# A change to a kernel

A Trainium2 kernel in raw Bass for eight cores. Each change is traced through the code before it is run; then its result is given, and at the end why.

## The inputs

From the reference program:

~~~python
kernel_name = 'mk_xattn_ffn_d2_seqx_r8_9bd6ae'
~~~

The reference program's inputs, by name, type and shape, before any split over the cores:

~~~text
x: float32 [16, 256, 128]
ctx_1024: float32 [16, 1601, 128]
mask_BxSxS2_ik1: int32 [16, 256, 1601]
mask_BxS_ik0: int32 [16, 256]
L0_xattn_Wq: float32 [16, 128, 8]
L0_xattn_bq: float32 [16, 8]
L0_xattn_Wk: float32 [16, 128, 8]
L0_xattn_bk: float32 [16, 8]
L0_xattn_Wv: float32 [16, 128, 8]
L0_xattn_bv: float32 [16, 8]
L0_xattn_Wo: float32 [128, 128]
L0_xattn_bo: float32 [128]
L0_ffn_gate_w: float32 [128, 4]
L0_ffn_gate_b: float32 [4]
L0_ffn_dp_w1: float32 [128, 64]
L0_ffn_dp_b1: float32 [64]
L0_ffn_dp_w2: float32 [64, 1]
L0_ffn_dp_b2: float32 [1]
L0_ffn_ew1: float32 [4, 128, 256]
L0_ffn_eb1: float32 [4, 256]
L0_ffn_ew2: float32 [4, 256, 128]
L0_ffn_eb2: float32 [4, 128]
L1_xattn_Wq: float32 [128, 1024]
L1_xattn_Wkv: float32 [128, 2048]
L1_xattn_Wout: float32 [1024, 128]
L1_xattn_bout: float32 [128]
L1_ffn_Wr: float32 [128, 16]
L1_ffn_Wg: float32 [16, 128, 64]
L1_ffn_Wu: float32 [16, 128, 64]
L1_ffn_Wd: float32 [16, 64, 128]
L1_ffn_Sg: float32 [128, 128]
L1_ffn_Su: float32 [128, 128]
L1_ffn_Sd: float32 [128, 128]
~~~

## The kernel

This version passes the check below. Parts that the changes do not touch are left out, as marked.

~~~python
from contextlib import ExitStack
import numpy as np
import concourse.bass as bass
from concourse import mybir
F32 = mybir.dt.float32
F16 = mybir.dt.float16
BF16 = mybir.dt.bfloat16
I32 = mybir.dt.int32
ALU = mybir.AluOpType
ACT = mybir.ActivationFunctionType
AX = mybir.AxisListType
P = 128
BANK = 512
CORES = 8
MASK_FILL = -1e30
# ... lines 16 to 28 left out
class Jobs:
# ... lines 30 to 36 left out
    def filled(self, job):
        return self.place[job] + 1
# ... lines 39 to 54 left out
def keep_warm(nc, bank, rows, columns, n):
    for _ in range(n):
        nc.tensor.matmul(bank, rows, columns, start=True, stop=True)
class Layernorm:
    def __init__(self, nc, ctx, sh, tag, split, turned=None, xn=None, x16=None):
        self.nc, self.sh, self.split, self.x16, self.whole = nc, sh, split, x16, x16 is None
        TT = sh.TT
# ... lines 62 to 72 left out
        self.s_xn = ctx.enter_context(nc.semaphore(f"{tag}_xn_tiles"))
# ... lines 74 to 78 left out
        nc, sh = self.nc, self.sh
# ... lines 80 to 90 left out
        nc, sh = self.nc, self.sh
# ... lines 92 to 112 left out
def cross_attention_0(nc, sh, a, B, SQ):
    ctx_in, mask_in = a["ctx_1024"], a["mask_BxSxS2_ik1"]
    Wq, bq, Wk, bk, Wv, bv, Wo, bo = (a["L0_xattn_" + n] for n in ("Wq", "bq", "Wk", "bk", "Wv", "bv", "Wo", "bo"))
    SK = ctx_in.shape[1]
    H, D, DK = Wq.shape
    G, HG, CP = 4, 4, 4
    KT = tiles(SK)
    NT = len(KT)
    CH = tiles(SK, BANK)
    NC = len(CH)
    U = G * NT
    UNITS = B * U
    QT = SQ // P
    TT = sh.TT
    assert HG * CP * DK == P and H == G * HG and H * DK == P and QT == 2 and B == 2
    INNER = a["L1_xattn_Wq"].shape[1]
    TB = BANK // P
    SLOTS, SCORES, LAG, PV_LAG, AHEAD = 5, 5, 2, 4, 2
    W = HG * DK
    K0_DIRECT = (0, 1)
    K0_PLACED = tuple((c,) for c in range(len(K0_DIRECT), NC))
    lead_in = [("ctxT", 0, 0), ("kd", 0, 0), ("q", 0, 0), ("mask", 0, 0), ("ctxT", 0, 1)]
# ... lines 135 to 137 left out
    for u, job in ((0, ("kd", 0, 1)), (1, ("mask", 0, 1)), (2, ("v", 0, 0)), (2, ("ctxT", 0, 2)), (3, ("k", 0, 2)),
                   (4, ("v", 0, 1)), (5, ("ctxT", 0, 3)), (5, ("k", 0, 0)), (6, ("mask", 0, 2)), (7, ("k", 0, 3)),
                   (8, ("k", 0, 1)), (9, ("v", 0, 2)), (9, ("q", 0, 1)), (10, ("mask", 0, 3)), (11, ("v", 0, 3))):
# ... lines 141 to 149 left out
    for c in range(NC):
        place(("mask", 1, c), 0, 3 * NT + 4 * c + 7) if c < 2 else place(("mask", 1, c), 1, 4 * c - 5)
        place(("v", 1, c), 0, 3 * NT + 4 * c + 8) if c < 1 else place(("v", 1, c), 1, 4 * c - 4)
    place(("y", 0), 1, PV_LAG + 2)
    order = lead_in + [j for u in range(UNITS) for j in at[u]] + [("y", B - 1)]
    jobs = Jobs([(j, "act" if j[:2] == ("ctxT", 0) and j[2] else "dve") for j in order], 2)
    q_jobs = [j for j in order if j[0] == "q"]
    def early(j):
# ... lines 158 to 165 stand in the diff
            return ctx.enter_context(nc.sbuf_tensor("a0_" + name, shape, dt))
        def ps(name, shape, dt=F32):
            return ctx.enter_context(nc.psum_tensor("a0_" + name, shape, dt))
        def sem(name):
            return ctx.enter_context(nc.semaphore("a0_" + name))
        w_in = sb("w_in", [D, 3, H, DK])
        wq_rows = sb("wq_rows", [D, G, CP, W])
# ... lines 173 to 183 stand in the diff
        ctx_rows = sb("ctx_rows", [P, NT, D])
        ctxT = [sb(f"ctxT{b}", [D, SK]) for b in range(B)]
        mask_i = sb("mask_i", [P, QT, SK], I32)
        fill = sb("fill", [P, QT, SK], BF16)
        fillT = sb("fillT", [P, NT, SQ], BF16)
        k_parts = [sb(f"k_parts{i}", [P, SK], F16) for i in range(2)]
        q_mix = sb("q_mix", [P, SQ], F16)
        k_op = [[sb(f"k_op{b}_{g}", [P, SK], F16) for g in range(G)] for b in range(B)]
        q_op = [[sb(f"q_op{b}_{g}", [P, HG, SQ], F16) for g in range(G)] for b in range(B)]
# ... lines 193 to 196 left out
        e = [sb(f"e{i}", [P, HG, SQ]) for i in range(SLOTS)]
        vn = [sb(f"vn{i}", [P, HG, 32]) for i in range(SLOTS)]
        attn = sb("attn", [P, G, SQ])
        yb = sb("yb", [P, QT, P])
        wq1_in = sb("wq1_in", [D, INNER])
        wkv1_in = sb("wkv1_in", [D, 2 * INNER])
        mask1_i = sb("mask1_i", [P, TT], I32)
        w_e1_in = sb("w_e1_in", list(sh.w_e1[0].shape))
        E0 = sh.b2_rows.shape[1]
# ... lines 206 to 226 stand in the diff
        s_ctx = sem("ctx_rest_in")
        s_mask_head = sem("mask_first_chunk_in")
        s_mask = sem("mask_rest_in")
# ... lines 230 to 236 stand in the diff
        s_fill = sem("fill_chunks")
        s_filled = sem("bank_filled")
        s_emptied = {"dve": sem("bank_emptied_dve"), "act": sem("bank_emptied_act")}
        s_hi = {"act": sem("hi_part_ready_act"), "dve": sem("hi_part_ready_dve")}
        s_k0 = [sem(f"k_placed_group0_{n}") for n in range(len(K0_PLACED))]
        s_k = [sem(f"k_placed_group{g}") for g in range(G)]
# ... lines 243 to 254 left out
        def wait_emptied(eng, job):
            who, count = jobs.emptied(job)
            eng.wait_ge(s_emptied[who], count)
        def wait_hi(eng, job):
            who = "act" if job in hi_by["act"] else "dve"
            eng.wait_ge(s_hi[who], hi_by[who].index(job) + 1)
# ... lines 261 to 279 left out
        def _(sp):
# ... lines 281 to 288 left out
            def load_mask(b, part, s):
                m = mask_in[b].rearrange("(t p) s -> p t s", p=P)
                sp.dma_start(mask_i[:, :, part], m[:, :, part]).then_inc(s, 16)
            def place_k(b, g, s0, r, s, copies=range(CP)):
# ... lines 293 to 313 stand in the diff
                wait_hi(sp, last)
                place_k(0, 0, s0, r, s_k0[n], (0, 2))
                wait_emptied(sp, last)
                place_k(0, 0, s0, r, s_k0[n], (1, 3))
                if n == len(K0_PLACED) - 2:
                    sp.wait_ge(s_filled, jobs.filled(("ctxT", 0, NC - 1)))
# ... lines 320 to 326 left out
            sp.wait_ge(s_fill, NC)
            load_mask(1, slice(0, BANK), s_mask_head)
            load_mask(1, slice(BANK, SK), s_mask)
            with nc.allow_non_contiguous_dma(reason="narrow weights, once"):
                for dst, src in late:
                    sp.dma_start(dst, src).then_inc(s_late, 16)
            wait_emptied(sp, ("k", 1, NC - 1))
            for g in range(1, G):
                sp.wait_ge(s_k[g], 16 * CP)
# ... lines 336 to 344 left out
        def _(pool):
            nc.gpsimd.memset(sh.ident[:, :], 0.0).then_inc(s_id, 1)
            pool.wait_ge(s_id, 1)
            nc.gpsimd.affine_select(out=sh.ident[:, :], in_=sh.ident[:, :], compare_op=ALU.not_equal, fill=1.0,
# ... lines 349 to 362 stand in the diff
            def place_q(job):
                _, b, g = job
                wait_emptied(pool, job)
                for i in range(HG):
                    nc.gpsimd.tensor_scalar(q_op[b][g][:, i, :], q_mix[:, :], head_rows[:, i:i + 1], 1.0,
                                            ALU.mult, ALU.mult).then_inc(s_qop, 1)
            def scaled_v(n):
# ... lines 370 to 378 left out
                nc.gpsimd.tensor_tensor(vn[slot][0:r, :, 0:DK],
                                        v[0:r, t, g * w:(g + 1) * w].rearrange("p (h k) -> p h k", h=HG),
                                        recip[slot][0:r, :].unsqueeze(2).to_broadcast([r, HG, DK]),
                                        ALU.mult).then_inc(s_vn, 1)
            def widen_wo():
                pool.wait_ge(s_wo, 32)
                pool.wait_ge(s_wide, 1)
                for g in range(G):
                    nc.gpsimd.tensor_scalar(wo_wide[:, g, :, 0:DK],
                                            wo_in[:, g * HG * DK:(g + 1) * HG * DK].rearrange("p (h k) -> p h k", h=HG),
                                            1.0, 1.0, ALU.mult, ALU.mult).then_inc(s_wide, 1)
            done = Steps()
            def rounded(dst, src):
                nc.gpsimd.tensor_scalar(dst, src, 1.0, 1.0, ALU.mult, ALU.mult).then_inc(s_prep, 1)
# ... lines 393 to 419 left out
            def scaled(src):
                def write():
                    nc.gpsimd.tensor_scalar(src, src, W_SCALE, 1.0, ALU.mult, ALU.mult).then_inc(s_prep, 1)
# ... lines 423 to 435 left out
            for b in range(B):
                for c in range(NC):
# ... lines 438 to 440 left out
            for pair, src, scale in ((sh.wk1, wkv1_in[:, 0:INNER], True), (sh.wv1, wkv1_in[:, INNER:], False),
                                     (sh.wq1, wq1_in[:, :], True)):
                if scale:
                    preparations.append(scaled(src))
# ... lines 445 to 459 stand in the diff
                if n == NT:
                    widen_wo()
                if n == U:
                    pool.wait_ge(s_late, 16 * len(late))
                    wait_emptied(pool, ("ctxT", B - 1, NC - 1))
# ... lines 465 to 467 left out
        def _(pe):
            def project(b, groups):
                out = bank[jobs.bank(("y", b))]
                for g in groups:
                    pe.wait_ge(s_att, b * G + g + 1)
# ... lines 473 to 477 left out
            def job(j, groups_done=0):
# ... lines 479 to 482 left out
                if j[0] == "ctxT":
                    _, b, c = j
                    pe.wait_ge(*((s_ctx, 16 * CTX_DMAS * (b + 1)) if c else (s_ctx_head, 16 * (b + 1))))
                    for t in range(4 * c, min(4 * c + 4, NT)):
                        r = KT[t][1]
                        mm = nc.tensor.transpose(bk_[:, (t % 4) * P:(t % 4) * P + r], ctx_rows[0:r, t, :],
                                                 sh.ident[0:r, 0:r])
                elif j[0] == "mask":
                    _, b, c = j
                    turned = bk_[:, :].bitcast(BF16)
                    pe.wait_ge(s_fill, b * NC + c + 1)
                    for t in range(4 * c, min(4 * c + 4, NT)):
                        s0, r = KT[t]
                        for q in range(QT):
                            at_ = (t % 4) * SQ + q * P
# ... lines 498 to 504 stand in the diff
                elif j[0] == "kd":
# ... lines 506 to 526 stand in the diff
                                              w_in[:, 2, :, :].rearrange("p h k -> p (h k)"), start=True, stop=True)
                elif j[0] == "wo":
                    pe.wait_ge(s_wide, 1 + G)
                    for g in range(G):
                        mm = nc.tensor.transpose(bk_[:, g * P:(g + 1) * P],
                                                 wo_wide[:, g, :, :].rearrange("p h k -> p (h k)"), sh.ident[:, :])
# ... lines 533 to 536 left out
                mm.then_inc(s_filled, 1)
            def scores(n):
# ... lines 539 to 541 left out
                if t == 0:
                    pe.wait_ge(s_qop, HG * (q_jobs.index(("q", b, g)) + 1))
# ... lines 544 to 546 left out
                elif b == g == 0 and t in [4 * chunks[0] for chunks in K0_PLACED]:
                    pe.wait_ge(s_k0[[4 * chunks[0] for chunks in K0_PLACED].index(t)], 16 * CP)
                elif t == 0:
                    pe.wait_ge(s_k[g], 16 * CP * (b + 1 if g else 1))
                if g == 0 and t % 4 == 0:
                    wait_emptied(pe, ("mask", b, t // 4))
# ... lines 553 to 562 left out
            def pv(n):
# ... lines 564 to 567 left out
                if t == 0 and n:
                    pe.wait_ge(s_att, b * G + g)
                for i in range(HG):
                    mm = nc.tensor.matmul(attn_acc[32 * i:32 * i + 32, g % 2, :], vn[n % SLOTS][0:r, i, :],
                                          e[n % SLOTS][0:r, i, :], start=(t == 0), stop=(t == NT - 1))
# ... lines 573 to 584 stand in the diff
                if n >= AHEAD:
                    scores(n)
                for j in at[n]:
                    job(j)
                if n >= PV_LAG:
                    pv(n - PV_LAG)
            for n in range(UNITS - PV_LAG, UNITS):
                pv(n)
                if n == UNITS - PV_LAG:
                    who, count = jobs.free(("y", B - 1))
                    pe.wait_ge(s_emptied[who], count)
                    wait_emptied(pe, ("wo",))
                    project(B - 1, range(G - 1))
            keep_warm(nc, score[0][:, 0, 0:P], sh.ident_bf[:, :], sh.ident_bf[:, :], 10)
# ... lines 599 to 605 stand in the diff
            if j[0] == "q" and q_jobs.index(j):
                eng.wait_ge(s_qop, HG * q_jobs.index(j))
            if j[0] == "k" and j[1]:
                for s in s_k0 + s_k[1:]:
                    eng.wait_ge(s, 16 * CP)
        @block.scalar
# ... lines 612 to 638 stand in the diff
                                         bias=bias).then_inc(s_hi["act"], 1)
                elif jobs.emptied(j)[0] == "act":
                    s0, r = CH[j[2]]
# ... lines 642 to 649 stand in the diff
                r = KT[n % U % NT][1]
                if n >= SLOTS:
                    act.wait_ge(s_pv, n - SLOTS + 1)
                for i in range(HG):
# ... lines 654 to 656 left out
                    ex = nc.scalar.activation(e[n % SLOTS][0:r, i, :], score[w % SCORES][0:r, i % 2, :], ACT.Exp,
                                              bias=neg_max[n % SLOTS][0:r, i:i + 1],
# ... lines 659 to 662 left out
        @block.vector
        def _(dve):
            dve.wait_ge(s_x, 16)
            for t in range(TT):
# ... lines 667 to 679 stand in the diff
                bk_ = bank[jobs.bank(j)]
                dve.wait_ge(s_filled, jobs.filled(j))
                if j[0] == "ctxT":
                    s0, r = CH[j[2]]
                    ins = nc.vector.tensor_copy(ctxT[j[1]][:, s0:s0 + r], bk_[:, 0:r])
                elif j[0] == "mask":
# ... lines 686 to 689 left out
                    if b:
                        dve.wait_ge(s_score, 2 * ((b - 1) * U + NT * (G - 1) + hi_))
                    ins = nc.vector.tensor_copy(fillT[0:r, lo:hi_, :],
                                                turned[0:r, 0:(hi_ - lo) * SQ].rearrange("p (t q) -> p t q", q=SQ))
                elif j[0] == "v":
                    _, b, c = j
                    lo, hi_ = 4 * c, min(4 * c + 4, NT)
                    r = KT[hi_ - 1][1]
                    if b:
                        dve.wait_ge(s_vn, (b - 1) * U + NT * (G - 1) + hi_)
                    ins = nc.vector.tensor_tensor(v[0:r, lo:hi_, :], bk_[0:r, 0:(hi_ - lo) * P].rearrange("p (t d) -> p t d", d=P),
                                                  bv_all[0:r, :].unsqueeze(1).to_broadcast([r, hi_ - lo, P]), ALU.add)
                elif j[0] == "kd":
                    s0, r = CH[j[2]]
                    dve.wait_ge(s_kd_hi, j[2] + 1)
                    for c in (1, 3):
                        rows = slice(c * W, (c + 1) * W)
                        x = k_op[0][0][rows, s0:s0 + r]
                        ins = nc.vector.scalar_tensor_tensor(out=x, in0=bk_[rows, 0:r], scalar=bk_rep[rows, :], in1=x,
# ... lines 709 to 711 left out
                elif j[0] in "qk":
                    bias, N = bias_of(j)
                    hi = high_part(j)
                    if j in hi_by["dve"]:
                        target_free(dve, j)
                        nc.vector.tensor_scalar(hi, bk_[:, 0:N], bias, None, ALU.add).then_inc(s_hi["dve"], 1)
# ... lines 718 to 755 left out
            def copy_attn(bg):
                b, g = divmod(bg, G)
                dve.wait_ge(s_pv, (bg + 1) * NT)
                if b:
                    dve.wait_ge(s_filled, jobs.filled(("y", b - 1)))
                nc.vector.tensor_copy(attn[:, g, :], attn_acc[:, g % 2, :]).then_inc(s_att, 1)
            dve.wait_ge(s_id, 2)
# ... lines 763 to 772 stand in the diff
                maximum(n)
            for n in range(UNITS):
                if n >= NT and n % NT == PV_LAG:
# ... lines 776 to 783 stand in the diff
                    reciprocal(n - LAG)
            for n in range(UNITS - LAG, UNITS):
                reciprocal(n)
            copy_attn(B * G - 1)
            empty(("y", B - 1))
            dve.wait_ge(s_y, B * (1 + QT))
def moe_ffn_0(nc, sh):
    TT, DH = sh.TT, sh.DH
    D, E, HE = sh.w_e1[0].shape
    HC = HE // P
    N = E * HC
    CH = tiles(sh.ctx16[0][0].shape[1], BANK)
    NC = len(CH)
    assert HC == 2 and TT * P == BANK and TT * (DH + E) <= BANK
    HBANKS, HIDS, YBANKS, VBANKS = 3, 4, 2, 2
    with ExitStack() as ctx:
        def sb(name, shape, dt=F32):
            return ctx.enter_context(nc.sbuf_tensor("f0_" + name, shape, dt))
        def ps(name):
            return ctx.enter_context(nc.psum_tensor("f0_" + name, [P, BANK], F32))
        def sem(name):
            return ctx.enter_context(nc.semaphore("f0_" + name))
# ... lines 806 to 822 left out
        ln = Layernorm(nc, ctx, sh, "ln1", split=True, turned=hbank[HBANKS - 1][:, :])
# ... lines 824 to 842 left out
        def _(pe):
            def project(m):
# ... lines 845 to 909 left out
        def _(act):
            def copy_early(m):
                kind, n = early[m]
                act.wait_ge(s_vfilled, m + 1)
                if kind == "k":
                    s0, r = CH[n]
                    nc.scalar.activation(sh.k[0][0][:, s0:s0 + r], vbank[m % VBANKS][:, 0:r], ACT.Copy,
                                         scale=1.0 / W_SCALE).then_inc(s_khi, 1)
                else:
                    nc.scalar.activation(sh.v[:, n, 0:BANK], vbank[m % VBANKS][:, :], ACT.Copy).then_inc(s_v, 1)
            def rectify(n):
# ... lines 921 to 923 left out
                nc.scalar.activation(hid[n % HIDS][:, :], hbank[n % HBANKS][:, :], ACT.Relu,
                                     bias=sh.b_e1[:, n:n + 1]).then_inc(s_hid, 1)
# ... lines 926 to 1038 left out
def cross_attention_1(nc, sh, a, B, SQ):
    D, INNER = sh.wq1[0].shape
    TT = sh.TT
    DH = sh.DIM_HEAD
    HP = INNER // P
    SK = sh.ctx16[0][0].shape[1]
    KT = tiles(SK)
    NT = len(KT)
    CH = tiles(SK, BANK)
    NC = len(CH)
    QT = SQ // P
    U = HP * QT
    UNITS = B * U
    PAIRS1 = B * HP
    SLOTS, BANKS, QPAIRS = 4, 4, 4
# ... lines 1054 to 1061 left out
    for n, (b, half) in enumerate(((0, 1), (1, 0), (1, 1))):
        for t in range(NT):
            extra[2 + PER * n + PER * t // NT].append(("v", b, half, t))
    for n in range(1, PAIRS1):
        b, p = divmod(n, HP)
        extra[max(0, QT * n - 3)].append(("q", b, p))
        for c in range(NC):
            extra[0 if n == 1 else QT * n - 3 + c // 2].append(("k", b, p, c))
    extra[U + 1].append(("y", 0))
    def step(s):
        first, second = ([("t", s - 1, i, c) for c in range(NC)] if 1 <= s <= UNITS else [] for i in range(2))
        pv = [("pv", s - 2)] if s >= 2 else []
        half = [[("scores", s, k)] if s < UNITS else [] for k in range(2)]
# ... lines 1075 to 1082 stand in the diff
    def emptier(j):
        if j[0] == "t":
            return "dve" if j[2:] in ((0, 3), (1, 0), (1, 2)) else "act"
        return "act" if j[0] in ("k", "pv") else "dve"
    jobs = Jobs([(j, emptier(j)) for j in order], BANKS)
    q_jobs, k_jobs = ([j for j in order if j[0] == kind] for kind in "qk")
    with ExitStack() as ctx:
        def sb(name, shape, dt=F32):
            return ctx.enter_context(nc.sbuf_tensor("a1_" + name, shape, dt))
        def ps(name, shape, dt=F32):
            return ctx.enter_context(nc.psum_tensor("a1_" + name, shape, dt))
        def sem(name):
            return ctx.enter_context(nc.semaphore("a1_" + name))
# ... lines 1096 to 1110 left out
        score = ps("score", [P, NC * BANK])
        bank = [ps(f"bank{i}", [P, BANK]) for i in range(BANKS)]
        x16 = [sh.xnT[:, :].bitcast(F16)[:, i * B * SQ:(i + 1) * B * SQ] for i in range(2)]
        ln = Layernorm(nc, ctx, sh, "ln2", split=True, x16=x16, turned=score[:, 0:BANK],
                       xn=outT[:, 0:TT * P // SQ, :].rearrange("p h q -> p (h q)").rearrange("p (t d) -> p t d", t=TT))
        s_filled = sem("bank_filled")
# ... lines 1117 to 1145 left out
        def _(sp):
            with nc.allow_non_contiguous_dma(reason="narrow weights, once"):
# ... lines 1148 to 1150 left out
                for m, (i, k, n) in enumerate(gu_pieces):
                    if m >= 2:
                        sp.wait_ge(s_split, m - 1)
                    src = a["L1_ffn_" + ("Sg", "Su")[i]]
                    if k < PAIRS:
                        src = a["L1_ffn_" + ("Wg", "Wu")[i]][2 * k:2 * (k + n)].rearrange("e d f -> d e f")
# ... lines 1157 to 1161 left out
        def _(pe):
            def project(b, pairs, out):
# ... lines 1164 to 1170 left out
            def job(j):
                if jobs.free(j):
                    who, count = jobs.free(j)
                    pe.wait_ge(s_emptied[who], count)
                bk_ = bank[jobs.bank(j)]
                if j[0] == "q":
                    _, b, p = j
                    for n, (x, y) in enumerate(PASSES):
                        mm = nc.tensor.matmul(bk_[:, 0:SQ], sh.wq1[x][:, p * P:(p + 1) * P],
                                              x16[y][:, b * SQ:(b + 1) * SQ], start=(n == 0), stop=(n == 2))
                elif j[0] == "k":
                    _, b, p, c = j
                    s0, r = CH[c]
                    for n, (x, y) in enumerate(PASSES):
                        mm = nc.tensor.matmul(bk_[:, 0:r], sh.wk1[x][:, p * P:(p + 1) * P],
                                              sh.ctx16[b][y][:, s0:s0 + r], start=(n == 0), stop=(n == 2))
                elif j[0] == "v":
                    _, b, half, t = j
                    s0, r = KT[t]
                    w = slice(half * BANK, (half + 1) * BANK)
                    for i, (x, y) in enumerate(PASSES):
                        mm = nc.tensor.matmul(bk_[0:r, :], sh.ctx16[b][x][:, s0:s0 + r], sh.wv1[y][:, w],
                                              start=(i == 0), stop=(i == 2))
                elif j[0] == "t":
                    _, d, i, c = j
                    pe.wait_ge(s_norm, 2 * d + i + 1)
                    for t in range(4 * c, min(4 * c + 4, NT)):
                        s0, r = KT[t]
                        mm = nc.tensor.transpose(bk_[0:r, (t % 4) * P:(t % 4 + 1) * P],
                                                 e[(2 * d + i) % SLOTS][:, s0:s0 + r], sh.ident[:, :])
                elif j[0] == "pv":
                    _, d = j
                    b, p, q = unit(d)
                    wait_emptied(pe, ("t", d, 1, NC - 2))
                    wait_emptied(pe, ("t", d, 1, NC - 1))
                    wait_emptied(pe, ("v", b, p // (HP // 2), NT - 1))
                    for t in range(NT):
                        r = KT[t][1]
                        for i in range(2):
                            h = 2 * p + i
                            mm = nc.tensor.matmul(bk_[DH * i:DH * (i + 1), 0:P], v[0:r, t, h * DH:(h + 1) * DH],
                                                  eT[d % 2][i][0:r, t, :], start=(t == 0), stop=(t == NT - 1),
                                                  skip_group_check=True)
                elif j[0] == "y":
                    mm = project(j[1], range(HP), bk_)
                mm.then_inc(s_filled, 1)
            def scores(d, half):
# ... lines 1218 to 1225 left out
                for s0, r in CH[2 * half:2 * half + 2]:
                    for m, (x, y) in enumerate(PASSES):
                        for i in range(2):
                            rows = slice(DH * i, DH * (i + 1))
# ... lines 1230 to 1259 left out
        def _(act):
            ln.scalar(act)
            ln.scalar_out(act)
            def q_high(j):
# ... lines 1264 to 1268 left out
                nc.scalar.activation(qT[0][:, n % QPAIRS, :], bank[jobs.bank(j)][:, 0:SQ], ACT.Copy,
                                     scale=-1.0 / W_SCALE).then_inc(s_qhi, 1)
            def copy_k(j):
# ... lines 1272 to 1275 left out
                nc.scalar.activation(k_in[m % 2][:, 0:r], bank[jobs.bank(j)][:, 0:r], ACT.Copy,
                                     scale=1.0 / W_SCALE).then_inc(s_emptied["act"], 1)
            def copy_turned(j):
# ... lines 1279 to 1281 left out
                dst, src = turned(j)
# ... lines 1283 to 1314 left out
        def _(pool):
            done = Steps()
            def split_k(j):
# ... lines 1318 to 1323 left out
                src = k_in[m % 2][:, 0:r]
# ... lines 1325 to 1328 left out
            def split_gu(m):
                def write():
                    i, k, n = gu_pieces[m]
                    src = w_gu_in[m % 2][:, 0:n, :]
# ... lines 1333 to 1368 left out
        def _(dve):
            def empty(j):
                dve.wait_ge(s_filled, jobs.filled(j))
                bk_ = bank[jobs.bank(j)]
                if j[0] == "y":
                    add_to_resid(j[1], bk_)
                elif j[0] == "q":
                    n = j[1] * HP + j[2]
                    dve.wait_ge(s_qhi, n + 1)
                    hi, lo = (x[:, n % QPAIRS, :] for x in qT)
                    nc.vector.scalar_tensor_tensor(out=lo, in0=bk_[:, 0:SQ], scalar=-1.0 / W_SCALE, in1=hi,
                                                   op0=ALU.mult, op1=ALU.subtract).then_inc(s_emptied["dve"], 1)
                elif j[0] == "v":
                    _, b, half, t = j
                    if b:
                        dve.wait_ge(s_filled, jobs.filled(("pv", U // 2 * (half + 1) - 1)))
                    r = KT[t][1]
                    nc.vector.tensor_copy(v[0:r, t, half * BANK:(half + 1) * BANK], bk_[0:r, :]).then_inc(s_emptied["dve"], 1)
                else:
                    if j[1] >= 2:
                        dve.wait_ge(s_filled, jobs.filled(("pv", j[1] - 2)))
                    dst, src = turned(j)
                    nc.vector.tensor_copy(dst, src).then_inc(s_emptied["dve"], 1)
# ... lines 1392 to 1441 left out
def moe_ffn_1(nc, sh, out):
    TT, E, F = sh.TT, sh.order.shape[1], sh.F
    D = sh.w_gu[0].shape[0]
# ... lines 1445 to 1450 left out
    with ExitStack() as ctx:
        def sb(name, shape, dt=F32):
            return ctx.enter_context(nc.sbuf_tensor("f1_" + name, shape, dt))
        def ps(name):
            return ctx.enter_context(nc.psum_tensor("f1_" + name, [P, BANK], F32))
        def sem(name):
            return ctx.enter_context(nc.semaphore("f1_" + name))
# ... lines 1458 to 1474 left out
        ln = Layernorm(nc, ctx, sh, "ln3", split=True)
# ... lines 1476 to 1492 left out
        block = ctx.enter_context(nc.Block())
        HALF = TT // 2
        def slot(n):
# ... lines 1496 to 1501 stand in the diff
            for n in range(N - LAST):
                pool.wait_ge(s_hi, n + 1)
                hi, lo = hid[n % HIDS]
# ... lines 1505 to 1514 left out
        def _(pe):
            def gate_up(n):
# ... lines 1517 to 1519 left out
                for k, dst in enumerate((gbank[n % RING], ubank[n % RING])):
                    for i, (w, x) in enumerate(PASSES):
                        if n + k == 0 and i < 2:
                            pe.wait_ge(*((ln.s_hi, 1) if i == 0 else (ln.s_lo, 1)))
# ... lines 1524 to 1526 left out
            def router():
                pe.wait_ge(ln.s_out, 1)
# ... lines 1529 to 1602 left out
        def _(dve):
# ... lines 1604 to 1630 left out
            for k in range(TOP):
                src = left if k else prob
# ... lines 1633 to 1677 left out
def program(nc, a, out):
    B, SQ, D = a["x"].shape
    SK = a["ctx_1024"].shape[1]
    TT = B * SQ // P
# ... lines 1682 to 1686 left out
        def sb(name, shape, dt=F32):
            return ctx.enter_context(nc.sbuf_tensor(name, shape, dt))
        sh = Shared()
        sh.TT, sh.DH, sh.F, sh.PAIRS, sh.DIM_HEAD = TT, DH, F, E1 * F // P, 64
        sh.resid = sb("resid", [P, TT, D])
        sh.xnT = sb("xnT", [D, B * SQ])
        sh.stats = sb("stats", [P, TT, 6])
        sh.ident = sb("ident", [P, P])
        sh.unused, sh.tables_brought = sb("unused", [P, 16]), 0
        sh.ident_bf = sb("ident_bf", [P, P], BF16)
        sh.ctx_space = [[sb(f"ctx16_{b}_{i}", [D, SK + SK % 2], F16) for i in range(2)] for b in range(B)]
        sh.ctx16 = [[x[:, 0:SK] for x in pair] for pair in sh.ctx_space]
        sh.wq1, sh.wk1, sh.wv1 = ([sb(f"{x}_{i}", [D, INNER], F16) for i in range(2)] for x in ("wq1", "wk1", "wv1"))
        sh.w_out1 = sb("w_out1", [P, INNER // P, D])
        sh.b_out1 = sb("b_out1", [P, D])
        sh.mask_fill = sb("mask_fill", [P, TT])
# ... lines 1703 to 1723 left out
        sh.w_gu = [sb(f"w_gu{i}", [D, 2, sh.PAIRS + 1, P], F16) for i in range(2)]
        sh.w_d = sb("w_d", [P, sh.PAIRS + 1, D])
        sh.w_router1 = sb("w_router1", [D, E1])
        sh.select = sb("select", [P, TT, E1, F], F16)
        sh.order = sb("order", [P, E1])
        sh.ident16 = sb("ident16", [P, P], F16)
# ... lines 1730 to 1749 left out
~~~

## The check

Each version is built for the chip and then run in the instruction-level simulator with its race detector on. The run must end, and the outputs must be finite and agree with the reference within bounds. A version can fail by a data race, a semaphore race, a deadlock, NaN or inf, wrong values, a read of memory that it has not written, or a refusal by the build. The simulator fills memory that was never written with NaN and refuses most reads of bytes that still belong to an earlier tile.

## Change 1, to the kernel above

~~~diff
--- before.py
+++ after.py
@@ -158,8 +158,8 @@
         return j in lead_in or j[:2] == ("k", 0)
     hi_by = {"act": [j for j in order if j[0] in "qk" and early(j)],
              "dve": [j for j in order if j[0] in "qk" and not early(j)]}
-    fill_at = {0: (0, 1), 3: (0, 2), 6: (0, 3)}
-    fill_at |= {NT + 17 + 2 * c: (1, c) for c in range(NC)}
+    fill_at = {1: (0, 2), 4: (0, 3)}
+    fill_at |= {NT + 15 + 2 * c: (1, c) for c in range(NC)}
     CTX_DMAS = 2 if SK % P else 1
     with ExitStack() as ctx:
         def sb(name, shape, dt=F32):
@@ -173,11 +173,13 @@
         wo_in = sb("wo_in", [P, P])
         wo_wide = sb("wo_wide", [P, G, HG, 32])
         wo_T = sb("wo_T", [P, G, P])
-        bk_col = sb("bk_col", [P, 1])
-        bk_rep = sb("bk_rep", [P, 1])
-        bq_raw = sb("bq_raw", [P, G])
+        bq_in = sb("bq_in", [G, W])
+        bk_in = sb("bk_in", [1, P])
+        bq_rows = sb("bq_rows", [G, CP, W])
+        bk_rows = sb("bk_rows", [1, CP, W])
+        bias_cols = sb("bias_cols", [P, G + 2])
+        bq_cols, bk_rep, bk_col = bias_cols[:, 0:G], bias_cols[:, G:G + 1], bias_cols[:, G + 1:G + 2]
         wk_rows = sb("wk_rows", [D, CP, W])
-        bq_cols = sb("bq_cols", [P, G])
         head_rows = sb("head_rows", [P, HG])
         bv_all = sb("bv_all", [P, P])
         bo_all = sb("bo_all", [P, P])
@@ -206,21 +208,24 @@
         b2_in = sb("b2_in", [1, E0, D])
         b2_low = [sb(f"b2_low{i}", [1, E0, D], BF16) for i in range(2)]
         score = [ps(f"score{i}", [P, HG // 2, SQ]) for i in range(SCORES)]
+        w_stage = [x[0:H, :, :].rearrange("h a b -> h (a b)") for x in e[2:5]]
+        w_turned = [x[:, :, :].rearrange("p h q -> p (h q)")[:, 0:P] for x in score[0:3]]
+        bias_turned = score[3][:, :, :].rearrange("p h q -> p (h q)")[:, 0:G + 2]
         attn_acc = ps("attn_acc", [P, 2, SQ])
         bank = [ps(f"bank{i}", [P, BANK]) for i in range(2)]
         ln = Layernorm(nc, ctx, sh, "ln0", split=False, turned=score[SCORES - 1][:, :, :].rearrange("p h q -> p (h q)"))
         s_x = sem("x_in")
-        s_wk = sem("k_weights_in")
-        s_wq = sem("q_weights_in")
-        s_wk_head = sem("k_weights_group0_in")
-        s_wq_head = sem("q_weights_group0_in")
-        s_b = sem("k_biases_in")
-        s_bk_rep = sem("k_biases_group0_in")
-        s_bq_in = sem("q_biases_in")
-        s_wk_rows = sem("wk_rows_written")
+        s_w_in = [sem(f"weights_in_{i}") for i in range(3)]
+        s_w_turned = [sem(f"weights_turned_{i}") for i in range(3)]
+        s_w = [sem(f"weights_placed_{i}") for i in range(3)]
+        s_b = sem("qk_biases_in")
+        s_bv = sem("v_biases_in")
+        s_b_turned = sem("qk_biases_turned")
+        s_b_cols = sem("qk_biases_placed")
+        s_wk_first = sem("wk_rows_written")
+        s_wq_first = sem("wq_rows_group0_written")
         s_kd = sem("k_direct_first_lo_ready")
         s_kd_hi = sem("k_direct_hi_ready")
-        s_wv = sem("v_weights_in")
         s_wo = sem("output_weights_in")
         s_late = sem("later_weights_in")
         s_ctx_head = sem("ctx_first_chunk_in")
@@ -230,7 +235,7 @@
         s_stats = sem("x_stats_done")
         s_const = sem("const_steps")
         s_wq_rows = sem("wq_rows_written")
-        s_bq = sem("bq_cols_written")
+        s_b_rows = sem("bias_rows_written")
         s_zero = sem("vn_zeroed")
         s_wide = sem("wo_wide_steps")
         s_id = sem("ident_steps")
@@ -293,21 +298,19 @@
                 for c in copies:
                     sp.dma_start(k_op[b][g][W * c:W * c + W, s0:s0 + r],
                                  k_parts[c % 2][W * g:W * g + W, s0:s0 + r]).then_inc(s, 16)
+            def load_w(i, w):
+                sp.dma_start(w_stage[i], w.rearrange("h d k -> h (d k)")).then_inc(s_w_in[i], 16)
             sp.dma_start(sh.resid[:, :, :], a["x"].rearrange("b (q p) d -> p (b q) d", p=P)).then_inc(s_x, 16)
+            load_w(1, Wk)
+            load_w(0, Wq)
             load_ctx(0)
-            with nc.allow_non_contiguous_dma(reason="narrow weights, once"):
-                sp.dma_start(w_in[:, 1, 0:HG, :], Wk[0:HG].rearrange("h d k -> d h k")).then_inc(s_wk_head, 16)
-                sp.dma_start(w_in[:, 0, 0:HG, :], Wq[0:HG].rearrange("h d k -> d h k")).then_inc(s_wq_head, 16)
+            sp.dma_start(bq_in[:, :], bq.rearrange("(g h) k -> g (h k)", g=G)).then_inc(s_b, 16)
+            sp.dma_start(bk_in[:, :], bk.rearrange("(o h) k -> o (h k)", o=1)).then_inc(s_b, 16)
             load_mask(0, slice(0, BANK), s_mask_head)
             load_ctx_rest(0)
-            with nc.allow_non_contiguous_dma(reason="narrow weights, once"):
-                sp.dma_start(w_in[:, 1, HG:, :], Wk[HG:].rearrange("h d k -> d h k")).then_inc(s_wk, 16)
-                sp.dma_start(w_in[:, 0, HG:, :], Wq[HG:].rearrange("h d k -> d h k")).then_inc(s_wq, 16)
-                sp.dma_start(bk_col[:, :], bk.rearrange("h (k o) -> (h k) o", o=1)).then_inc(s_b, 16)
-            with nc.allow_non_contiguous_dma(reason="narrow weights, once"):
-                sp.dma_start(w_in[:, 2, :, :], Wv.rearrange("h d k -> d h k")).then_inc(s_wv, 16)
-                sp.dma_start(bv_all[:, :], bv.rearrange("(o h) k -> o (h k)", o=1).to_broadcast([P, P])).then_inc(s_wv, 16)
+            load_w(2, Wv)
             load_mask(0, slice(BANK, SK), s_mask)
+            sp.dma_start(bv_all[:, :], bv.rearrange("(o h) k -> o (h k)", o=1).to_broadcast([P, P])).then_inc(s_bv, 16)
             for n, chunks in enumerate(K0_PLACED):
                 last = ("k", 0, chunks[-1])
                 s0, r = CH[chunks[0]][0], sum(CH[c][1] for c in chunks)
@@ -349,14 +352,18 @@
                                     base=0, pattern=[[-1, P]], channel_multiplier=1).then_inc(s_id, 1)
             pool.wait_ge(s_id, 2)
             nc.gpsimd.tensor_scalar(sh.ident_bf[:, :], sh.ident[:, :], 1.0, 1.0, ALU.mult, ALU.mult).then_inc(s_id, 1)
-            def repeated(dst, which, g, scale, s):
-                src = w_in[:, which, g * HG:(g + 1) * HG, :].rearrange("d h k -> d (h k)")
-                nc.gpsimd.tensor_scalar(dst, src.unsqueeze(1).to_broadcast([D, CP, W]), scale, 1.0,
-                                        ALU.mult, ALU.mult).then_inc(s, 1)
-            pool.wait_ge(s_wk_head, 16)
-            repeated(wk_rows[:, :, :], 1, 0, 1.0, s_wk_rows)
-            pool.wait_ge(s_wq_head, 16)
-            repeated(wq_rows[:, 0, :, :], 0, 0, 0.125, s_wq_rows)
+            def fill_chunk(b, c):
+                s0, r = CH[c]
+                pool.wait_ge(*((s_mask, 16 * (b + 1)) if c else (s_mask_head, 16 * (b + 1))))
+                if b and c == 0:
+                    pool.wait_ge(s_filled, jobs.filled(("mask", b - 1, NC - 1)))
+                nc.gpsimd.tensor_scalar(fill[:, :, s0:s0 + r], mask_i[:, :, s0:s0 + r], 0.0, MASK_FILL,
+                                        ALU.is_equal, ALU.mult).then_inc(s_fill, 1)
+            pool.wait_ge(s_b, 32)
+            nc.gpsimd.tensor_scalar(bk_rows[:, :, :], bk_in[:, 0:W].unsqueeze(1).to_broadcast([1, CP, W]), 1.0, 1.0,
+                                    ALU.mult, ALU.mult).then_inc(s_b_rows, 1)
+            nc.gpsimd.tensor_scalar(bq_rows[:, :, :], bq_in[:, :].unsqueeze(1).to_broadcast([G, CP, W]), 0.125, 1.0,
+                                    ALU.mult, ALU.mult).then_inc(s_b_rows, 1)
             for x in vn:
                 nc.gpsimd.memset(x[:, :, :], 0.0).then_inc(s_zero, 1)
             nc.gpsimd.memset(wo_wide[:, :, :, :], 0.0).then_inc(s_wide, 1)
@@ -445,15 +452,21 @@
                 for k in range(INNER // BANK):
                     preparations += split_w1(pair, src, k)
             assert len(preparations) <= U
+            fill_chunk(0, 0)
             pool.wait_ge(s_const, 1)
             place_q(("q", 0, 0))
+            fill_chunk(0, 1)
+            pool.wait_ge(s_w[0], 1)
+            for g in range(1, G):
+                src = w_in[:, 0, g * HG:(g + 1) * HG, :].rearrange("d h k -> d (h k)")
+                nc.gpsimd.tensor_scalar(wq_rows[:, g, :, :], src.unsqueeze(1).to_broadcast([D, CP, W]), 0.125, 1.0,
+                                        ALU.mult, ALU.mult).then_inc(s_wq_rows, 1)
             pool.wait_ge(s_zero, SLOTS)
-            pool.wait_ge(s_wq, 16)
-            for g in range(1, G):
-                repeated(wq_rows[:, g, :, :], 0, g, 0.125, s_wq_rows)
             for n in range(UNITS):
                 b, u = divmod(n, U)
                 scaled_v(n)
+                if n in fill_at:
+                    fill_chunk(*fill_at[n])
                 for job in at[n + 1] if n + 1 < UNITS else []:
                     if job[0] == "q":
                         place_q(job)
@@ -498,7 +511,7 @@
                             mm = nc.tensor.transpose(turned[0:r, at_:at_ + P], fill[:, q, s0:s0 + r], sh.ident_bf[:, :])
                 elif j[0] == "q":
                     _, b, g = j
-                    pe.wait_ge(s_wq_rows, g + 1)
+                    pe.wait_ge(*((s_wq_rows, g) if g else (s_wq_first, 1)))
                     pe.wait_ge(ln.s_out, 1)
                     mm = nc.tensor.matmul(bk_[:, 0:SQ], wq_rows[:, g, :, :].rearrange("d c w -> d (c w)"),
                                           sh.xnT[:, b * SQ:(b + 1) * SQ], start=True, stop=True)
@@ -506,21 +519,20 @@
                     _, b, c = j
                     s0, r = CH[c]
                     wait_emptied(pe, ("ctxT", b, c))
-                    pe.wait_ge(s_wk_rows, 1)
+                    pe.wait_ge(s_wk_first, 1)
                     mm = nc.tensor.matmul(bk_[:, 0:r], wk_rows[:, :, :].rearrange("d c w -> d (c w)"),
                                           ctxT[b][:, s0:s0 + r], start=True, stop=True)
                 elif j[0] == "k":
                     _, b, c = j
                     s0, r = CH[c]
                     wait_emptied(pe, ("ctxT", b, c))
-                    pe.wait_ge(s_wk_head, 16)
-                    pe.wait_ge(s_wk, 16)
+                    pe.wait_ge(s_w[1], 1)
                     mm = nc.tensor.matmul(bk_[:, 0:r], w_in[:, 1, :, :].rearrange("d h k -> d (h k)"),
                                           ctxT[b][:, s0:s0 + r], start=True, stop=True)
                 elif j[0] == "v":
                     _, b, c = j
                     wait_emptied(pe, ("ctxT", b, c))
-                    pe.wait_ge(s_wv, 32)
+                    pe.wait_ge(s_w[2], 1)
                     for t in range(4 * c, min(4 * c + 4, NT)):
                         s0, r = KT[t]
                         mm = nc.tensor.matmul(bk_[0:r, (t % 4) * P:(t % 4 + 1) * P], ctxT[b][:, s0:s0 + r],
@@ -573,12 +585,32 @@
                 mm.then_inc(s_pv, 1)
             pe.wait_ge(s_id, 3)
             keep_warm(nc, attn_acc[:, 0, 0:P], sh.ident_bf[:, :], sh.ident_bf[:, :], 20)
+            def turn_w(i):
+                pe.wait_ge(s_w_in[i], 16)
+                rows = w_stage[i].rearrange("h (d k) -> h k d", k=DK)
+                for k in range(DK):
+                    mm = nc.tensor.transpose(w_turned[i][:, k * H:(k + 1) * H], rows[:, k, :], sh.ident[0:H, 0:H])
+                mm.then_inc(s_w_turned[i], 1)
+            def turn_biases():
+                pe.wait_ge(s_b_rows, 2)
+                nc.tensor.transpose(bias_turned[:, 0:G], bq_rows[:, :, :].rearrange("g c w -> g (c w)"), sh.ident[0:G, 0:G])
+                nc.tensor.transpose(bias_turned[:, G:G + 1], bk_rows[:, :, :].rearrange("g c w -> g (c w)"),
+                                    sh.ident[0:1, 0:1])
+                nc.tensor.transpose(bias_turned[:, G + 1:G + 2], bk_in[:, :], sh.ident[0:1, 0:1]).then_inc(s_b_turned, 1)
+            turn_w(1)
+            turn_w(0)
             job(lead_in[0])
-            keep_warm(nc, attn_acc[:, 0, 0:P], sh.ident_bf[:, :], sh.ident_bf[:, :], 8)
+            turn_biases()
+            keep_warm(nc, attn_acc[:, 0, 0:P], sh.ident_bf[:, :], sh.ident_bf[:, :], 6)
             ln.tensor(pe)
-            for j in lead_in[1:]:
+            for j in lead_in[1:-1]:
                 job(j)
-            keep_warm(nc, attn_acc[:, 0, 0:P], sh.ident_bf[:, :], sh.ident_bf[:, :], 6)
+            turn_w(2)
+            job(lead_in[-1])
+            keep_warm(nc, attn_acc[:, 0, 0:P], sh.ident_bf[:, :], sh.ident_bf[:, :], 4)
+            for i in range(3):
+                pe.wait_ge(s_w[i], 1)
+            pe.wait_ge(s_b_cols, 1)
             for n in range(AHEAD):
                 scores(n)
             for n in range(UNITS):
@@ -599,7 +631,7 @@
             job(("y", B - 1), groups_done=G - 1)
             keep_warm(nc, score[0][:, 0, 0:P], sh.ident_bf[:, :], sh.ident_bf[:, :], 16)
         def bias_of(j):
-            return (bq_cols[:, j[2]:j[2] + 1], SQ) if j[0] == "q" else (bk_col[:, 0:1], CH[j[2]][1])
+            return (bq_cols[:, j[2]:j[2] + 1], SQ) if j[0] == "q" else (bk_col, CH[j[2]][1])
         def high_part(j):
             return q_mix[:, :] if j[0] == "q" else k_parts[0][:, CH[j[2]][0]:CH[j[2]][0] + CH[j[2]][1]]
         def target_free(eng, j):
@@ -612,27 +644,26 @@
         def _(act):
             act.wait_ge(s_id, 2)
             bring_table(nc, sh, ACT.Sqrt)
-            with nc.allow_non_contiguous_dma(reason="narrow biases, once"):
-                for c in range(CP):
-                    act.dma_start(bk_rep[c * W:(c + 1) * W, :],
-                                  bk[0:HG].rearrange("h (k o) -> (h k) o", o=1)).then_inc(s_bk_rep, 16)
-                for c in range(CP):
-                    act.dma_start(bq_raw[c * W:(c + 1) * W, :],
-                                  bq.rearrange("(g h) k -> (h k) g", g=G)).then_inc(s_bq_in, 16)
             ln.scalar(act)
+            def repeat_group0(dst, i, scale, s):
+                act.wait_ge(s_w_turned[i], 1)
+                src = w_turned[i].rearrange("d (k h) -> d h k", k=DK)[:, 0:HG, :]
+                nc.scalar.activation(dst.rearrange("d c (h k) -> d c h k", h=HG),
+                                     src.unsqueeze(1).to_broadcast([D, CP, HG, DK]), ACT.Copy, scale=scale).then_inc(s, 1)
+            def place_w(i):
+                act.wait_ge(s_w_turned[i], 1)
+                nc.scalar.activation(w_in[:, i, :, :], w_turned[i].rearrange("d (k h) -> d h k", k=DK),
+                                     ACT.Copy).then_inc(s_w[i], 1)
             def empty(j):
                 if j[0] == "kd":
                     s0, r = CH[j[2]]
                     act.wait_ge(s_filled, jobs.filled(j))
-                    act.wait_ge(s_bk_rep, 16 * CP)
+                    act.wait_ge(s_b_cols, 1)
                     nc.scalar.activation(k_op[0][0][:, s0:s0 + r], bank[jobs.bank(j)][:, 0:r], ACT.Identity,
-                                         bias=bk_rep[:, 0:1]).then_inc(s_kd_hi, 1)
+                                         bias=bk_rep).then_inc(s_kd_hi, 1)
                 elif j in hi_by["act"]:
                     act.wait_ge(s_filled, jobs.filled(j))
-                    if j[0] == "q":
-                        act.wait_ge(s_bq, 1)
-                    else:
-                        act.wait_ge(s_b, 16)
+                    act.wait_ge(s_b_cols, 1)
                     target_free(act, j)
                     bias, N = bias_of(j)
                     nc.scalar.activation(high_part(j), bank[jobs.bank(j)][:, 0:N], ACT.Identity,
@@ -642,8 +673,14 @@
                     act.wait_ge(s_filled, jobs.filled(j))
                     nc.scalar.activation(ctxT[j[1]][:, s0:s0 + r], bank[jobs.bank(j)][:, 0:r],
                                          ACT.Copy).then_inc(s_emptied["act"], 1)
-            for j in lead_in:
+            repeat_group0(wk_rows[:, :, :], 1, 1.0, s_wk_first)
+            repeat_group0(wq_rows[:, 0, :, :], 0, 0.125, s_wq_first)
+            place_w(1)
+            place_w(0)
+            for j in lead_in[:-1]:
                 empty(j)
+            place_w(2)
+            empty(lead_in[-1])
             for n in range(UNITS):
                 for j in at[n - 1] if n else []:
                     empty(j)
@@ -667,13 +704,6 @@
                 nc.vector.bn_stats(sh.stats[:, t, :], sh.resid[:, t, :]).then_inc(s_stats, 1)
             dve.wait_ge(s_stats, TT)
             ln.vector(dve)
-            def fill_chunk(b, c):
-                s0, r = CH[c]
-                dve.wait_ge(*((s_mask, 16 * (b + 1)) if c else (s_mask_head, 16 * (b + 1))))
-                if b and c == 0:
-                    dve.wait_ge(s_filled, jobs.filled(("mask", b - 1, NC - 1)))
-                nc.vector.tensor_scalar(fill[:, :, s0:s0 + r], mask_i[:, :, s0:s0 + r], 0.0, MASK_FILL,
-                                        ALU.is_equal, ALU.mult).then_inc(s_fill, 1)
             def empty(j):
                 if jobs.emptied(j)[0] != "dve":
                     return
@@ -763,10 +793,9 @@
             nc.vector.tensor_reduce(head_rows[:, :], sh.ident[:, :].rearrange("p (c h k) -> p h c k", c=CP, h=HG),
                                     AX.XY, ALU.add).then_inc(s_const, 1)
             empty(lead_in[0])
+            dve.wait_ge(s_b_turned, 1)
+            nc.vector.tensor_copy(bias_cols[:, :], bias_turned).then_inc(s_b_cols, 1)
             ln.vector_out(dve)
-            dve.wait_ge(s_bq_in, 16 * CP)
-            nc.vector.tensor_scalar(bq_cols[:, :], bq_raw[:, :], 0.125, None, ALU.mult).then_inc(s_bq, 1)
-            fill_chunk(0, 0)
             for j in lead_in[1:]:
                 empty(j)
             for n in range(AHEAD):
@@ -776,8 +805,6 @@
                     copy_attn(n // NT - 1)
                 if n >= AHEAD:
                     maximum(n)
-                if n in fill_at:
-                    fill_chunk(*fill_at[n])
                 for j in at[n - 1] if n else []:
                     empty(j)
                 if n >= LAG:
@@ -1075,8 +1102,8 @@
         v, k, other = ([j for j in extra[s] if j[0] in kind] for kind in ("v", "k", "qy"))
         if s == UNITS + 1:
             return pv + [("project", HP - 1, HP)]
-        end = [("project", 0, HP - 1)] if s == UNITS else []
-        return [*half[0], *pv, *v, *k, *other, *half[1], *first, *second, *end]
+        most = [("project", 0, HP - 1)] if s == UNITS else []
+        return [*half[0], *most, *pv, *v, *k, *other, *half[1], *first, *second]
     steps = [step(s) for s in range(STEPS)]
     lead_in = [("v", 0, 0, V_EARLY), ("v", 0, 0, V_EARLY + 1), ("q", 0, 0), ("v", 0, 0, V_EARLY + 2)]
     order = lead_in + [j for todo in steps for j in todo if j[0] in ("t", "v", "k", "q", "pv", "y")]
@@ -1496,6 +1523,7 @@
             return n - 1 if n else N - 1
         @block.gpsimd
         def _(pool):
+            pool.wait_ge(ln.s_xn, TT)
             nc.gpsimd.tensor_scalar(w_d[0][:, :, :], sh.w_d[:, :, :], 1.0, 1.0, ALU.mult, ALU.mult).then_inc(s_wd, 1)
             pool.wait_ge(s_wd, 1)
             nc.gpsimd.tensor_tensor(w_d[1][:, :, :], sh.w_d[:, :, :], w_d[0][:, :, :], ALU.subtract).then_inc(s_wd, 1)
~~~

### Trace

1. Hunks in order.
- `fill_at`: batch 0 keys become 1 and 4, batch 1 keys `NT + 15 + 2c`.
- Bias buffers: `bk_col`, `bk_rep`, `bq_raw`, `bq_cols` give way to `bq_in`, `bk_in`, `bq_rows`, `bk_rows` and slices of `bias_cols`.
- `w_stage` overlays `e[2:5]`; `w_turned` overlays `score[0:3]`; `bias_turned` overlays `score[3]`.
- Semaphores: `s_w_in`, `s_w_turned`, `s_w`, `s_bv`, `s_b_turned`, `s_b_cols`, `s_b_rows`, `s_wk_first`, `s_wq_first` replace the weight and bias ones, `s_wv` included.
- SP: whole-weight loads, bias row loads, `bv_all` on `s_bv`.
- Pool: `fill_chunk` arrives, bias rows are repeated, `wq_rows` groups 1 to 3 are made.
- PE: waits of `q`, `kd`, `k`, `v` change; `turn_w` and `turn_biases` are added.
- ACT: bias DMAs go; `repeat_group0` and `place_w` come.
- DVE: `fill_chunk` goes; `bias_cols` copy comes.
- `cross_attention_1`: the first `project` moves ahead of `pv` in step `UNITS`.
- `moe_ffn_1`: Pool first waits `ln.s_xn` for `TT`.

2. Weight shapes. `HG * CP * DK == P` gives DK = 8, H = 16, W = 32. An `e` tile row holds 4·256 = 1024 fp32 (`QT == 2`, so SQ = 256), and a head's weights are D·8 = 1024 with D = 128. `rows[:, k, :]` is [16, 128]; its transpose is [128, 16] at columns 16k to 16k+15, so for k = 0 columns 0–15, k = 4 columns 64–79, k = 7 columns 112–127. Reading as `"d (k h) -> d h k"` puts element 16k+h at (h, k), which is the layout of the old load. `repeat_group0` takes heads 0 to 3 four times, with the old scales 1.0 and 0.125. Values agree.

3. Does the `e` overlay meet `exp`? ACT writes `e[2]` at n = 2, after `place_w(1)`, `place_w(0)` and `place_w(2)`, each behind `act.wait_ge(s_w_turned[i], 1)`. That increment is on the last transpose, and the Trainium skill's TensorE page says matmuls complete in program order. PE reads the stage only after `pe.wait_ge(s_w_in[i], 16)`, one DMA per semaphore. This closes.

4. Do the `score` overlays meet `scores(0)`? PE waits `s_w[0..2]` and `s_b_cols` before the first `scores`. The two `repeat_group0` reads are covered by `s_wk_first` in `kd` and `s_wq_first` in `q`, both in `lead_in[1:-1]`. Each `score` tile is 2·256·4 = 2048 bytes, one bank, so ACT reading one while PE fills another does not collide. LN's `turned` is `score[4]`, outside the overlays.

5. Biases. Pool waits `s_b` for 32, the full count of its two DMAs, then makes two rows and raises `s_b_rows` to 2. PE waits 2, which also orders its read of `bk_in` behind the DMAs. Transposes of [4,128], [1,128], [1,128] fill columns 0–3, 4 and 5 of `bias_turned`; `bias_cols` slices them as `bq_cols`, `bk_rep`, `bk_col`. DVE has one PSUM input in its copy, which is legal. ACT waits `s_b_cols`. DVE writes and later reads `bk_rep` itself: the `kd` branch first has `dve.wait_ge(s_kd_hi, j[2] + 1)`, and ACT raises that only after `s_b_cols` is 1. Ordered.

6. `fill_chunk` on Pool: can it deadlock? GpSimd touches only `mask_i` and `fill`, both SBUF. Chunks (0,0) and (0,1) precede the unit loop; `mask(0,0)` in the lead-in needs `s_fill` 1, raised before `place_q`. Chunk (0,2) follows `scaled_v(1)`, whose reciprocal comes at DVE step 3; `mask(0,2)` is listed at unit 6. Chunk (0,3) follows `scaled_v(4)`, DVE step 6, against `mask(0,3)` listed at unit 10. With LAG = 2, Pool's n corresponds to DVE's n + 2, so the batch 1 keys match the old 17. `sp.wait_ge(s_fill, NC)` still means four chunks read before `mask_i` is reloaded. No cycle is seen.

7. Now the removed waits. `s_wk_head` and `s_wk` became `s_w[1]`; `s_wq` became `s_w[0]` on Pool; `s_bq` and `s_bk_rep` became `s_b_cols`. `s_wv` carried two DMAs, `w_in[:, 2]` and `bv_all`, and PE's `pe.wait_ge(s_wv, 32)` covered both. Its replacement `pe.wait_ge(s_w[2], 1)` covers only the weights, which now pass through DMA, PE and ACT. Who waits for `bv_all`?

8. The load is `sp.dma_start(bv_all[:, :], ...).then_inc(s_bv, 16)`. `s_bv` occurs twice in the diff: at its creation and at this increment. The name is new, and lines left out are common to both versions, so none of them can wait on it.

9. The reader is DVE's `v` branch, printed whole:
`ins = nc.vector.tensor_tensor(v[0:r, lo:hi_, :], bk_[...], bv_all[0:r, :]...)`. Its waits are `s_filled` for the job and, for b = 1 only, `s_vn`. For `("v", 0, 0)`, listed at unit 2, `s_filled` is raised by PE after `s_w[2]` and `ctxT(0,0)` emptied. `s_w[2]` traces back to `s_w_in[2]`, the Wv DMA.

10. Could another semaphore order it by chance? `load_w(2, Wv)` and the mask load are issued before the `bv_all` DMA. Their completion says nothing about a later DMA. The Trainium skill's DMA page says completion is not FIFO per issuing engine and that only the full count, not a partial one, shows that data has landed. SP's later `place_k` copies wait first for `("k", 0, 2)`, listed at unit 3, so nobody has waited for them by `("v", 0, 0)` at unit 2, and they give its read no order either. In the old code the chain was `s_wv` ≥ 32, PE, `s_filled`, DVE; that chain is cut. So the DMA write of `bv_all` and DVE's read have nothing between them, on any schedule.

11. Timing probably lands the bias well before unit 2, so the bytes are likely right in the simulator's run; the missing order remains, and it is what a race detector reports. A stale or NaN read would be the second face of the same fault.

12. `cross_attention_1`. At step `UNITS`, pairs 0 to HP−2 need `pv` up to unit UNITS−3, queued in step UNITS−1, so their data need is met in order. The accumulator that the final `project` uses, and its waits, are among lines left out. `score` takes four banks if NC = 4 and `bank` the other four, so the target is reused space; whether its last readers are waited for cannot be settled here.

13. `moe_ffn_1`: `ln.s_xn` exists as `self.s_xn`; its increments are left out. The wait only delays Pool's `w_d` work, and nothing printed shows a cycle.

14. Space: the new bias tiles add under 2 KiB per partition, and the total cannot be formed.

15. Weighing: the staged weights, bias columns and moved fill all close. The certain fault is `bv_all`: its DMA signals `s_bv`, which nothing waits on, and DVE reads it in every `v` job from the first. The reordered `project` is only an open possibility and comes later. The forecast is an unordered DMA write against a VectorE read, reported as a data race on `bv_all`.

Verdict before the run: it fails with a data race (chance of passing: 4 in 100).

### Result

The version failed with a data race.

~~~text
RaceCondition: Single-core race (core 0)
READ(a0_bv_all) without proper synchronization with prior op WRITE(a0_bv_all) that updates a0_v_biases_in to 16, but this READ only waited on a0_v_biases_in >= 0. The prior op is SDMA packets on HWDGE queue of SP (qSPDynamicHW) engines 0,1,2,3,4,5,6,7,8,9,10,11,12,13,14,15 (#11 on engine 0).
Prior Instruction I-63 :  SP DMACopy out=[dt.float32@a0_bv_all_set:[[128, 128], [1, 128]]] in=[dt.float32@in_L0_xattn_bv_set:[[0, 128], [1, 128]]] queue=qSPDynamicHW mode=Copy oob_is_err=True cce_op=AluOpType.bypass single_packet=False ant_dge_precooked=True  update:S[a0_v_biases_in]+=16
Current Instruction I-3000 : DVE TensorTensor wait:S[a0_bank_filled]>=8 out=[dt.float32@a0_v_set:[[1664, 128], [1, 512]]] in=[dt.float32@a0_bank1_set:[[512, 128], [1, 512]], dt.float32@a0_bv_all_set:[[128, 128], [0, 4], [1, 128]]] op=AluOpType.add  update:S[a0_bank_emptied_dve]++1
~~~

## Trying a fix

Steps 7 to 10 found this fault: a0_v_biases_in is s_bv, raised to 16 by the bv_all DMA, while I-3000, DVE's add for a v job, waited on it only >= 0. DVE must wait for 16 at that read, its only printed reader.

~~~diff
--- before.py
+++ after.py
@@ -728,4 +728,5 @@
                     if b:
                         dve.wait_ge(s_vn, (b - 1) * U + NT * (G - 1) + hi_)
+                    dve.wait_ge(s_bv, 16)
                     ins = nc.vector.tensor_tensor(v[0:r, lo:hi_, :], bk_[0:r, 0:(hi_ - lo) * P].rearrange("p (t d) -> p t d", d=P),
                                                   bv_all[0:r, :].unsqueeze(1).to_broadcast([r, hi_ - lo, P]), ALU.add)
~~~

The wait counts the DMA's full increment immediately before the read, for both batches. SP issues that DMA before its K0_PLACED waits, so no cycle with DVE appears, and no space is added. The main remaining risk is a hidden second fault: in cross_attention_1 the early project now precedes the last transposes, and its target and waits are left out. That leaves a pass likely but not certain. Chance of passing: 77 in 100.

The patched version passed the check.

The run confirms the repair: with DVE held until `s_bv` reaches 16 the check passes, on the simulator only, not on a chip. The wait cures the fault and adds no order beyond what the read needs; after the first `v` job it is already met. Nothing of the change is given up. A `pe.wait_ge(s_bv, 16)` beside `pe.wait_ge(s_w[2], 1)` would also order the read, but would hold the matmuls, which do not use the bias. The forecast's doubt about the early `project` rested on left-out lines; the passing run shows no fault there.

## Why change 1 failed

The deciding rule, from the Trainium skill's DMA page: completion is not FIFO per issuing engine, and only the full completion count, not a partial one, shows that data has landed. Before the change `s_wv` counted both DMAs, and PE's `pe.wait_ge(s_wv, 32)` stood before the matmuls that raise `s_filled`, so DVE's wait on `s_filled` carried the order. On a chip the same order is missing, so DVE could add stale or partly landed bias bytes if the DMA were late; not run.

The trace in hindsight. Steps 7 to 10 decided it, and they hold: the old total of 32 split in two, the new semaphore without a waiter, the DVE read, and the cut chain.

Step 11's guess about timing stays open; the message reports order and says nothing of the bytes read. Step 12's doubt about the early `project` and step 13's about the `ln.s_xn` wait rested on left-out lines. The patched version has both changes and passes the check, so the check finds no fault in either. Step 14's missing total is settled by the build succeeding.

To carry over. When a semaphore that counted two DMAs is split, list every reader of each destination, also those ordered only through another engine's wait on the old total, and find each one's new wait. A newly created semaphore that is incremented but never waited on is a sign of such a gap; it is a fault where a reader of the destination has no other order behind the DMA.
